# A change to a kernel

A Trainium2 kernel in raw Bass. Each change is traced through the code before it is run; then its result is given, and at the end why.

## The inputs

The reference program's inputs, by name, type and shape:

~~~text
x: float32 [64, 128, 128]
ctx_768: float32 [64, 77, 96]
mask_1x1xSxS2_bk0: bool [1, 1, 128, 77]
L0_xattn_ln_gamma: float32 [128]
L0_xattn_ln_beta: float32 [128]
L0_xattn_Wq: float32 [128, 1024]
L0_xattn_Wkv: float32 [96, 2048]
L0_xattn_Wo: float32 [1024, 128]
L0_xattn_bo: float32 [128]
L0_ffn_ln_gamma: float32 [128]
L0_ffn_ln_beta: float32 [128]
L0_ffn_fc1_q: int32 [128, 512]
L0_ffn_fc1_scales: float32 [1, 512]
L0_ffn_fc1_bias: float32 [512]
L0_ffn_fc2_q: int32 [512, 128]
L0_ffn_fc2_scales: float32 [4, 128]
L0_ffn_fc2_bias: float32 [128]
L1_xattn_Wq: float32 [128, 512]
L1_xattn_Wk: float32 [96, 512]
L1_xattn_Wv: float32 [96, 512]
L1_xattn_Wo: float32 [512, 128]
L1_xattn_bo: float32 [128]
L1_ffn_W1: float32 [512, 128]
L1_ffn_b1: float32 [512]
L1_ffn_W2: float32 [128, 512]
L1_ffn_b2: float32 [128]
L2_xattn_Wq: float32 [128, 1024]
L2_xattn_Wk: float32 [96, 1024]
L2_xattn_Wv: float32 [96, 1024]
L2_xattn_Wo: float32 [1024, 128]
L2_xattn_bo: float32 [128]
L2_ffn_gate_W: float32 [128, 8]
L2_ffn_W1: float32 [8, 128, 64]
L2_ffn_b1: float32 [8, 64]
L2_ffn_W2: float32 [8, 64, 128]
L2_ffn_b2: float32 [8, 128]
L2_ffn_Ws1: float32 [128, 64]
L2_ffn_bs1: float32 [64]
L2_ffn_Ws2: float32 [64, 128]
L2_ffn_bs2: float32 [128]
L2_ffn_route_scale: float32 []
L3_xattn_Wq: float32 [128, 128]
L3_xattn_bq: float32 [128]
L3_xattn_Wk: float32 [96, 128]
L3_xattn_bk: float32 [128]
L3_xattn_Wv: float32 [96, 128]
L3_xattn_bv: float32 [128]
L3_ffn_W1: float32 [8, 128, 512]
L3_ffn_b1: float32 [8, 512]
L3_ffn_W2: float32 [8, 512, 128]
L3_ffn_b2: float32 [8, 128]
L3_ffn_Wr: float32 [128, 8]
L3_ffn_br: float32 [8]
L3_ffn_gamma: float32 [128]
L3_ffn_beta: float32 [128]
~~~

## The kernel

This version passes the check below. Parts that the changes do not touch are left out, as marked.

~~~python
from contextlib import ExitStack
from itertools import islice
import numpy as np
import concourse.bass as bass
import concourse.mybir as mybir
F32 = mybir.dt.float32
F32R = mybir.dt.float32r
BF16 = mybir.dt.bfloat16
ALU = mybir.AluOpType
ACT = mybir.ActivationFunctionType
AX = mybir.AxisListType
ds = bass.ds
P = 128
BATCH = 64
KEYS = 77
CDIM = 96
HEAD = 64
GT = 4
GROUPS = BATCH // GT
GCOLS = GT * KEYS
# ... lines 21 to 24 left out
    def __init__(self, sem, credit=0):
        self.sem, self.credit, self.base = sem, credit, credit
# ... lines 27 to 32 left out
        self.sem, self.base, self.credit, self.total = sem, base, credit, total
    def at(self, n):
        return n + self.base
    def free(self, n):
        return n + 1 + (self.base - self.credit)
def for_groups(eng, body, peel=1):
# ... lines 39 to 41 left out
    for left in range(2 * peel - 1, -1, -1):
        body(GROUPS - 1 - left, 1 - left % 2, left)
def three_passes(eng, out, lhs, rhs, start=True, stop=True):
    eng.matmul(out, lhs[0], rhs[0], start=start, stop=False)
    eng.matmul(out, lhs[0], rhs[1], start=False, stop=False)
    return eng.matmul(out, lhs[1], rhs[0], start=False, stop=stop)
def bc(ap, n):
    return ap.unsqueeze(2).broadcast_to([ap.shape[0], ap.shape[1], n])
class Core:
    def __init__(self, nc, ctx, ins, out):
        self.nc, self.ctx, self.ins, self.out = nc, ctx, ins, out
        self.x = self.sb(ctx, "x", [P, BATCH, P], F32)
        self.ident = self.sb(ctx, "ident", [P, P], F32)
# ... lines 55 to 74 left out
    def sb(self, ctx, name, shape, dt):
        return ctx.enter_context(self.nc.sbuf_tensor(name, shape, dt))
    def bank(self, n):
        if n < 3:
            return self.ps_s[:, n, :]
        if n < 5:
            return self.ps_p[:, n - 3, :]
        return self.ps_t[:, n - 5, :] if n < 7 else self.ps_o[:, :]
# ... lines 83 to 90 left out
        for who, sem, credit in self.credits:
# ... lines 92 to 96 left out
    def step(self, eng, ins):
        ins.then_inc(self.claim.sem, 1)
        self.n += 1
        eng.wait_ge(self.claim.sem, self.claim.at(self.n))
class LayerNorm:
    def __init__(self, core, twice=False, bias=None, dest=None, once=False):
        self.dest = dest or (lambda g, k: core.z[:, k, :])
        self.core, self.twice, self.bias = core, twice, bias
# ... lines 105 to 123 left out
    def pool(self, eng, g, par=0):
        c, n = self.core, 0
        def step(ins):
            nonlocal n
            ins.then_inc(self.rstd_step.sem, 1)
            n += 1
            eng.wait_ge(self.rstd_step.sem, self.rstd_step.at(self.pool_steps * g + n))
# ... lines 131 to 167 left out
        self.core, self.mv, self.rstd = core, core.tail_mv, core.tail_rstd
# ... lines 169 to 195 left out
        c, cols = self.core, ds(GT * g, GT)
# ... lines 197 to 206 left out
    def __init__(self, core, tail, bias=None, dest=None):
        self.core, self.batch, self.bias, self.once = core, tail, bias, False
# ... lines 209 to 233 left out
class Setup(Phase):
# ... lines 235 to 238 left out
        self.core = core
        ctx = core.ctx
        self.scope = ExitStack()
        core.ct_scope = ExitStack()
        ctx.callback(core.ct_scope.close)
        core.ct_hi = core.sb(core.ct_scope, "ct_hi", [CDIM, BATCH * KEYS], F32R)
        core.ct_lo = core.sb(core.ct_scope, "ct_lo", [CDIM, BATCH * KEYS], F32R)
# ... lines 246 to 254 left out
    def cols(self, n):
# ... lines 256 to 274 left out
        eng.affine_select(out=c.ident[:, :], in_=c.ident[:, :], compare_op=ALU.not_equal, fill=1.0,
                          base=0, pattern=[[-1, P]], channel_multiplier=1)\
# ... lines 277 to 312 left out
class CrossAttention(Phase):
    WIN = 8
# ... lines 315 to 317 left out
    STAGES = 5
    PART = 8
    def __init__(self, core, name, heads, wq, wk, wv, wo, bo, before, twice=False,
                 gamma=None, beta=None, mask=None, setup=None, tail=False):
        self.core, self.name, self.heads, self.before = core, name, heads, before
# ... lines 323 to 341 left out
        self.first = self.vuses + H + self.key_plan[-1]
        self.per_window = 2 * H + self.vuses
        self.gcyc = GT * self.uses + 1
        sb, ctx = core.sb, ExitStack()
# ... lines 346 to 351 left out
        self.bias = sb(ctx, n("bias"), [P, P], F32)
# ... lines 353 to 359 left out
        self.zt = sb(ctx, n("zt"), [P, 2, GT * P], F32)
# ... lines 361 to 380 left out
        cl = core.claim
# ... lines 382 to 452 left out
        par, k = i // GT, i % GT
# ... lines 454 to 463 left out
        sem = self.w_loaded.sem
# ... lines 465 to 489 left out
    def store_values(self, eng, w, u):
        block, part = u * 2 // self.quads, (u * 2 % self.quads) // 2
        slot, n = u % self.STAGES, self.value_rows(2 * u)
# ... lines 493 to 505 left out
        n, sem = P * self.full, self.val_in[t % 2].sem
# ... lines 507 to 511 left out
    def project_keys(self, eng, bank, g, h):
        c, cols = self.core, ds(GCOLS * g, GCOLS)
        three_passes(eng, bank[:, 0:GCOLS], [w[:, h, :] for w in (self.mt_hi, self.mt_lo)],
                     [q[:, cols] for q in (c.ct_hi, c.ct_lo)]).then_inc(self.proj_done.sem, 1)
    def project_values(self, eng, bank, w, v):
# ... lines 517 to 521 left out
        cols = [q[:, GT * quad:GT * quad + GT, :].rearrange("c h d -> c (h d)") for q in (self.vo_hi, self.vo_lo)]
# ... lines 523 to 526 left out
        bank = self.core.ps_p[:, place % 2, :]
# ... lines 528 to 546 left out
    def scores(self, eng, t, b, zt, keys, first=False):
# ... lines 548 to 552 left out
        mm = eng.matmul(o, zt, keys[:, h0:h0 + nh, :], start=True, stop=not self.masked)
# ... lines 554 to 570 left out
    def tensor(self, eng):
# ... lines 572 to 574 left out
        def turn_weights(p):
            cols = slice(P * p, P * p + P)
# ... lines 577 to 654 left out
    def copy_values(self, eng, u, bank, w, v):
        unit, n = v // 2, self.value_rows(v)
        slot, turn = unit % self.STAGES, unit // self.STAGES
# ... lines 658 to 664 left out
        u, bank = self.use(w, place), self.core.ps_p[:, place % 2, :]
# ... lines 666 to 669 left out
    def copy_zt(self, eng, par, u, slot):
        c = self.core
        eng.wait_ge(self.t_done.sem, self.t_done.at(u + 1))
        if self.affine:
            eng.activation(self.zt[:, par, :], c.ps_t[:, slot, :], ACT.Identity,
                           scale=self.gb[:, 0:1], bias=self.gb[:, 1:2]).then_inc(self.t_copied.sem, 1)
        else:
            eng.activation(self.zt[:, par, :], c.ps_t[:, slot, :], ACT.Copy)\
               .then_inc(self.t_copied.sem, 1)
# ... lines 679 to 693 left out
    def scalar(self, eng):
        c, H = self.core, self.heads
        eng.wait_ge(self.before.sem, self.before.at(1))
        for p in range(self.pairs + 1):
# ... lines 698 to 703 left out
            if p >= 1:
                eng.wait_ge(self.prod_done.sem, self.prod_done.at(p))
                for s in range(2):
                    for w in range(2):
                        eng.activation((self.mt_hi, self.vo_hi)[w][:, 2 * (p - 1) + s, :],
                                       self.products_bank(p - 1, s)[:, w * P:(w + 1) * P], ACT.Copy,
                                       scale=(HEAD ** -0.5, 1.0)[w]).then_inc(self.hi_done.sem, 1)
# ... lines 711 to 877 left out
    def copy_window(self, eng, w):
        c, cols = self.core, ds(KEYS * self.WIN * w, KEYS * self.WIN)
# ... lines 880 to 883 left out
class Hidden(Phase):
    RING = 4
    row_bias = False
    def setup(self, before, widths, func, ln):
        core = self.core
        self.before, self.widths, self.func = before, widths, func
        self.C = len(widths)
        cl = core.claim
        self.ln = ln
        G, C = GROUPS, self.C
        self.zt_turned = cl("zt_turned", G)
        self.zt_copied = cl("zt_copied", G)
        self.zt_hi_done = cl("zt_hi_done", G)
        self.zt_split = cl("zt_split", G)
        self.hid_done = cl("hid_done", C * G)
        self.act_done = cl("act_done", C * G)
# ... lines 900 to 903 left out
        sb = self.core.sb
        self.zt = sb(ctx, n + "zt", [P, GT * P], F32)
        self.zt_parts = [sb(ctx, f"{n}zt{h}", [P, 2, GT * P], F32R) for h in ("hi", "lo")]
# ... lines 907 to 917 left out
    def hidden(self, eng, g, par, first=False):
        eng.wait_ge(self.zt_split.sem, self.zt_split.at(g + 1))
        z = [p[:, par, :] for p in self.zt_parts]
        for c in range(self.C):
            if c >= self.RING:
                eng.wait_ge(self.act_done.sem, self.act_done.at(self.C * g + c - self.RING + 1))
            elif not first:
                older = max(j for j in range(self.C) if j % self.RING == c)
                eng.wait_ge(self.act_done.sem, self.act_done.at(self.C * (g - 1) + older + 1))
            w = self.widths[c]
            three_passes(eng, self.hbank(c)[0:w, :],
                         [q[:, c * P:c * P + w] for q in self.w1], z).then_inc(self.hid_done.sem, 1)
    def wait_hidden(self, eng, g):
        eng.wait_ge(self.act_done.sem, self.act_done.at(self.C * (g + 1)))
    def output(self, eng, g, par, tiles=range(GT)):
# ... lines 933 to 953 left out
        def step(g, par, left):
            if left > 0:
                self.hidden(eng, g + 1, 1 - par)
                self.turn_gates(eng, g + 1, 1 - par, (0, 1))
            if left > 1:
                self.turn_z(eng, g + 2, par)
            self.output(eng, g, par, (0, 1))
            if left > 0:
                self.turn_gates(eng, g + 1, 1 - par, (2, 3))
            self.output(eng, g, par, (2, 3))
            if left > 0:
                self.turn_gates(eng, g + 1, 1 - par, (4,))
        for_groups(eng, step)
    def copy_zt(self, eng, g, par, first=False):
        if not first:
            eng.wait_ge(self.zt_split.sem, self.zt_split.at(g))
        eng.wait_ge(self.zt_turned.sem, self.zt_turned.at(g + 1))
        src = self.core.bank(5)
        if self.affine is not None:
            ins = eng.activation(self.zt[:, :], src, ACT.Identity, scale=self.affine[:, 0:1],
                                 bias=self.affine[:, 1:2])
        else:
            ins = eng.activation(self.zt[:, :], src, ACT.Copy)
        ins.then_inc(self.zt_copied.sem, 1)
    def activate(self, eng, g, par, first=False):
        eng.wait_ge(self.added.sem, self.added.free(g))
        for c in range(self.C):
            w = self.widths[c]
            eng.wait_ge(self.hid_done.sem, self.hid_done.at(self.C * g + c + 1))
            eng.activation(self.hid[0:w, par, c, :], self.hbank(c)[0:w, :], self.func,
                           bias=self.b1[0:w, c:c + 1]).then_inc(self.act_done.sem, 1)
# ... lines 985 to 988 left out
        def step(g, par, left):
            if left > 0:
                self.activate(eng, g + 1, 1 - par)
            if left > 1:
                self.copy_zt(eng, g + 2, par)
                self.stage_gates(eng, g + 2, par)
# ... lines 995 to 997 left out
    def split_zt(self, eng, g, par):
        eng.wait_ge(self.zt_copied.sem, self.zt_copied.at(g + 1))
        hi, lo = (p[:, par, :] for p in self.zt_parts)
# ... lines 1001 to 1003 left out
    def apply_gates(self, eng, g, par, which=range(5)):
# ... lines 1005 to 1028 left out
        def step(g, par, left):
            if left > 1:
                self.ln.vector_z(eng, g + 2)
            if left > 2:
                self.ln.vector_stats(eng, g + 3)
            if left > 0:
                self.apply_gates(eng, g + 1, 1 - par, (0, 1))
            if left > 1:
                self.split_zt(eng, g + 2, par)
            if left > 0:
                self.apply_gates(eng, g + 1, 1 - par, (2, 3, 4))
            if left > 1:
                self.keep_once(eng, g + 2, par)
            self.add_output(eng, g, par)
# ... lines 1043 to 1053 left out
class SiluFfn(Hidden):
    F = 512
    row_bias = True
    LOW = 32
    def __init__(self, core, before):
        self.core = core
        self.i = {k[len("L0_ffn_"):]: v for k, v in core.ins.items() if k.startswith("L0_ffn_")}
        C = self.F // P
        sb, ctx = core.sb, ExitStack()
        self.affine = sb(ctx, "f0_gb", [P, 2], F32)
        self.b1 = sb(ctx, "f0_b1", [P, C], F32)
        self.bias = sb(ctx, "f0_b2", [P, P], F32)
# ... lines 1066 to 1068 left out
        self.w2 = self.s2 = sb(ctx, "f0_w2", [P, C, P], F32)
        self.w1 = [sb(ctx, f"f0_w1{h}", [P, self.F], F32R) for h in ("hi", "lo")]
# ... lines 1071 to 1102 left out
    def vector(self, eng):
# ... lines 1104 to 1119 left out
        bias = self.bias[:, :].unsqueeze(1).broadcast_to([P, GT, P])
# ... lines 1121 to 1135 left out
class QuantFfn(Phase):
    F = 512
# ... lines 1138 to 1142 left out
        self.core, self.before = core, before
        i = core.ins
        self.src = {k: i["L1_ffn_" + k] for k in ("W1", "b1", "W2", "b2")}
        self.C = C = self.F // P
        sb, ctx = core.sb, ExitStack()
# ... lines 1148 to 1150 left out
        self.b1 = sb(ctx, n("b1"), [P, C], F32)
# ... lines 1152 to 1170 left out
        self.bias = self.row[:, :, :].rearrange("p s b -> p (s b)")
        cl, G = core.claim, GROUPS
        self.loaded = cl("w_loaded", 16 * 3)
        self.chain = Chain(cl("quant_step", 90))
# ... lines 1175 to 1187 left out
        self.hid_done = cl("hid_done", C * G)
        self.act_done = cl("act_done", C * G)
# ... lines 1190 to 1209 left out
        s, sem = self.src, self.loaded.sem
        eng.wait_ge(self.before.sem, self.before.at(1))
        with self.core.nc.allow_non_contiguous_dma("small columns"):
            eng.dma_start(self.w[:, 0], s["W1"].rearrange("(c p) d -> p c d", p=P)).then_inc(sem, 16)
            eng.dma_start(self.w[:, 1], s["W2"].rearrange("p (c h) -> p c h", c=self.C)).then_inc(sem, 16)
            eng.dma_start(self.b1[:, :], s["b1"].rearrange("(c p) -> p c", p=P)).then_inc(sem, 16)
# ... lines 1216 to 1245 left out
        do = lambda ins: self.chain.step(eng, ins)
# ... lines 1247 to 1260 left out
    def vector(self, eng):
        c, C, T = self.core, self.C, self.TILES
        do = lambda ins: self.chain.step(eng, ins)
# ... lines 1264 to 1285 left out
        eng.tensor_scalar(self.wq[:], self.w[:], MAGIC, None, ALU.subtract).then_inc(self.wq_ready.sem, 1)
# ... lines 1287 to 1302 left out
        by, to = self.row[:, 0, :], self.row[:, 1, :]
# ... lines 1304 to 1311 left out
        def range_h(g):
            h = self.h[:, ds(g, 1), :, :].rearrange("p a c t -> p (a c t)")
            eng.wait_ge(self.act_done.sem, self.act_done.at(C * g + C))
            eng.tensor_reduce(self.rng[:, 0, ds(g, 1)], h, AX.X, ALU.max).then_inc(self.ranged.sem, 1)
            eng.tensor_reduce(self.rng[:, 1, ds(g, 1)], h, AX.X, ALU.min, negate=True).then_inc(self.ranged.sem, 1)
        for g in range(3):
            round_z(g, g % 2)
        def step(g, par, left):
            range_h(g)
            if left > 2:
                round_z(g + 3, 1 - par)
        for_groups(eng, step, peel=2)
# ... lines 1324 to 1332 left out
        for first in (1, 2):
# ... lines 1334 to 1342 left out
        def integers(g, par, first=False):
# ... lines 1344 to 1352 left out
        def step(g, par, left):
            if left > 0:
                integers(g + 1, 1 - par)
            if left > 1:
                round_h(g + 2)
            eng.wait_ge(self.out_done.sem, self.out_done.at(g + 1))
            xg = c.x[:, ds(GT * g, GT), :].rearrange("p k d -> p (k d)")
            eng.scalar_tensor_tensor(out=xg, in0=c.bank(7 - 3 * par), scalar=self.sc[:, 1, 4:5], in1=xg,
                                     op0=ALU.mult, op1=ALU.add).then_inc(self.added.sem, 1)
        for_groups(eng, step, peel=2)
# ... lines 1363 to 1368 left out
    def tensor(self, eng):
        c, C = self.core, self.C
# ... lines 1371 to 1386 left out
        def hidden(g, par, first=False):
            eng.wait_ge(self.zqt_ready.sem, self.zqt_ready.at(g + 1))
            for k in range(C):
                if not first:
                    eng.wait_ge(self.act_done.sem, self.act_done.at(C * (g - 1) + k + 1))
                eng.matmul(c.bank(k), self.wt[:, 0, k, :], self.zqt(par),
                           start=True, stop=True).then_inc(self.hid_done.sem, 1)
# ... lines 1394 to 1397 left out
        def step(g, par, left):
            if left > 0:
                hidden(g + 1, 1 - par)
            if left > 2:
                turn_z(g + 3, 1 - par)
        for_groups(eng, step, peel=2)
        eng.wait_ge(self.bias_ready.sem, self.bias_ready.at(1))
        def output(g, par, first=False):
# ... lines 1406 to 1422 left out
    def scalar(self, eng):
        c, C = self.core, self.C
# ... lines 1425 to 1442 left out
        def gelu(g):
            for k in range(C):
                eng.wait_ge(self.hid_done.sem, self.hid_done.at(C * g + k + 1))
                eng.activation(self.h[:, ds(g, 1), k, :].rearrange("p a t -> p (a t)"), c.bank(k), ACT.Gelu,
                               scale=self.sc[:, 0, 4:5], bias=self.b1[:, k:k + 1]).then_inc(self.act_done.sem, 1)
# ... lines 1448 to 1454 left out
        def step(g, par, left):
            if left > 1:
                eng.wait_ge(self.hid_done.sem, self.hid_done.at(C * g + C))
                copy_z(g + 2, par)
            if left > 2:
                shift_z(g + 3, 1 - par)
            if left > 0:
                gelu(g + 1)
        for_groups(eng, step, peel=2)
# ... lines 1464 to 1468 left out
        def integers(g, par, first=False):
# ... lines 1470 to 1479 left out
        def step(g, par, left):
            if left > 0:
                integers(g + 1, 1 - par)
            if left > 2:
                shift_h(g + 3)
        for_groups(eng, step, peel=2)
class TopTwo:
    def __init__(self, core, ctx, name, chain, parts=P, tiles=BATCH):
        sb, self.shape = core.sb, [parts, tiles, 8]
        n = lambda s: f"{name}_{s}"
        self.chain = chain
# ... lines 1491 to 1495 left out
        self.first = sb(ctx, n("first"), [parts, 2, tiles], F32)
# ... lines 1497 to 1504 left out
        do = lambda ins: self.chain.step(eng, ins)
# ... lines 1506 to 1516 left out
class GatedFfn(Hidden):
    E = 8
    H = 64
    RING = 3
    AHEAD = 4
# ... lines 1522 to 1524 left out
    def __init__(self, core, before, attention):
        self.core = core
        i = {k[len("L2_ffn_"):]: v for k, v in core.ins.items() if k.startswith("L2_ffn_")}
        self.i = i
        sb, ctx = core.sb, ExitStack()
        n = lambda s: "f2_" + s
        E, H = self.E, self.H
        self.attention, attention.after = attention, self
        with ExitStack() as beside:
            self.b1 = sb(beside, n("b1"), [P, 5], F32)
            self.gw = sb(beside, n("gate_w"), [P, E], F32)
            self.rs = sb(beside, n("route_scale"), [P, 1], F32)
            self.w1f = sb(beside, n("w1"), [P, 4 * P + H], F32)
# ... lines 1538 to 1609 left out
    def split_weights(self, eng):
        eng.wait_ge(self.loaded.sem, self.loaded.at(16 * self.loads))
        eng.tensor_copy(self.w1[0][:, :], self.w1f[:, :]).then_inc(self.w1_high.sem, 1)
        eng.wait_ge(self.w1_high.sem, self.w1_high.at(1))
        eng.tensor_tensor(self.w1[1][:, :], self.w1f[:, :], self.w1[0][:, :].bitcast(F32), ALU.subtract)\
           .then_inc(self.w1_split.sem, 1)
    def make_selector(self, eng):
# ... lines 1617 to 1620 left out
        eng.tensor_copy(self.select[:, :, :], bc(self.pick[:, :], self.H)).then_inc(self.select_step.sem, 1)
# ... lines 1622 to 1637 left out
    def turn_z(self, eng, g):
        c = self.core
        eng.wait_ge(self.ln.z_ready.sem, self.ln.z_ready.at(GT * g + GT))
        if 0 < g < self.AHEAD:
            eng.wait_ge(self.zt_hi_done.sem, self.zt_hi_done.at(g))
# ... lines 1643 to 1647 left out
    def logits(self, eng, g):
        use = self.logit_use(g)
        eng.wait_ge(self.zt_copied.sem, self.zt_copied.at(g + 1))
# ... lines 1651 to 1655 left out
    def turn_gates(self, eng, g):
# ... lines 1657 to 1659 left out
        eng.wait_ge(self.zt_hi_done.sem, self.zt_hi_done.at(last + 1))
# ... lines 1661 to 1672 left out
    def wait_hidden(self, eng, g):
        eng.wait_ge(self.act_done.sem, self.act_done.at(5 * g + 5))
        eng.wait_ge(self.rows_copied.sem, self.rows_copied.at(2 * g + 2))
        eng.wait_ge(self.ring_taken.sem, self.ring_taken.at(self.gate_use(g, 3) + 1))
    def tensor(self, eng):
# ... lines 1678 to 1683 left out
        eng.wait_ge(self.w1_split.sem, self.w1_split.at(1))
# ... lines 1685 to 1714 left out
    def copy_zt(self, eng, g):
        src = self.core.bank(5)
        if g >= 2:
            eng.wait_ge(self.zt_split.sem, self.zt_split.at(g - 1))
            eng.wait_ge(self.ring_done.sem, self.ring_done.at(self.logit_use(g - 2) + 1))
        if g >= self.AHEAD:
            eng.wait_ge(self.hid_done.sem, self.hid_done.at(5 * (g - self.AHEAD) + 5))
        eng.wait_ge(self.zt_turned.sem, self.zt_turned.at(g + 1))
        eng.activation(self.zt[:, g % 2, :], src, ACT.Copy).then_inc(self.zt_copied.sem, 1)
        eng.activation(self.zt_parts[0][:, g % self.AHEAD, :], src, ACT.Copy).then_inc(self.zt_hi_done.sem, 1)
    def copy_gates(self, eng, g):
# ... lines 1726 to 1730 left out
        eng.activation(self.gate_rows[0:2 * E, g % 2, :], src, ACT.Copy).then_inc(self.rows_copied.sem, 1)
        eng.activation(self.hid[self.H:self.H + 2 * E, g % 2, 4, :], src, ACT.Copy)\
           .then_inc(self.rows_copied.sem, 1)
    def exponentials(self, eng, n):
        score = self.score[:, n % 2].rearrange("p b e -> p (b e)")
        eng.wait_ge(self.ring_taken.sem, self.ring_taken.at(self.logit_use(2 * n + 1) + 1))
        eng.activation(score, score, ACT.Exp, scale=-1.0).then_inc(self.exp_ready.sem, 1)
# ... lines 1738 to 1759 left out
    def split_zt(self, eng, g):
        slot = g % self.AHEAD
        hi, lo = (p[:, slot, :] for p in self.zt_parts)
        eng.wait_ge(self.zt_hi_done.sem, self.zt_hi_done.at(g + 1))
        eng.tensor_tensor(lo, self.zt[:, g % 2, :], hi.bitcast(F32), ALU.subtract).then_inc(self.zt_split.sem, 1)
# ... lines 1765 to 1779 left out
    def weigh(self, eng, n):
# ... lines 1781 to 1790 left out
        hi, lo = (self.gates[:, n % 2, :, s, :] for s in range(2))
# ... lines 1792 to 1796 left out
    def apply_gates(self, eng, g, j):
        use = self.gate_use(g, j)
        h = self.hid[:, g % 2, j, :]
        eng.wait_ge(self.act_done.sem, self.act_done.at(5 * g + j + 1))
        eng.wait_ge(self.ring_done.sem, self.ring_done.at(use + 1))
        eng.tensor_tensor(h, self.ring_bank(use), h, ALU.mult).then_inc(self.ring_taken.sem, 1)
    def vector(self, eng):
        c = self.core
        eng.wait_ge(self.before.sem, self.before.at(1))
        eng.memset(self.w2[self.H:P, 4, :], 0.0).then_inc(self.w2_clear.sem, 1)
# ... lines 1807 to 1826 left out
        for g in range(GROUPS):
# ... lines 1828 to 1846 left out
            eng.wait_ge(self.added.sem, self.added.at(g + 1))
# ... lines 1848 to 1854 stand in the diff
        i = {k[len("L3_xattn_"):]: v for k, v in core.ins.items() if k.startswith("L3_xattn_")}
        self.i = i
        sb, ctx = core.sb, ExitStack()
# ... lines 1858 to 1861 left out
        self.wkp = [sb(ctx, n("wk" + h), [CDIM, P], F32R) for h in ("hi", "lo")]
        self.wvp = [sb(ctx, n("wv" + h), [CDIM, P], F32R) for h in ("hi", "lo")]
# ... lines 1864 to 1894 left out
    def sync(self, eng):
        i, sem = self.i, self.loaded.sem
        eng.wait_ge(self.before.sem, self.before.at(1))
        with self.core.nc.allow_non_contiguous_dma("small columns"):
            for dst, src in ((self.wq, i["Wq"]), (self.wk, i["Wk"]), (self.wv, i["Wv"]),
                             (self.bq, i["bq"].unsqueeze(1)), (self.bk, i["bk"].unsqueeze(1)),
                             (self.bias, i["bv"].partition_broadcast(P))):
                eng.dma_start(dst[:, :], src).then_inc(sem, 16)
    def gpsimd(self, eng):
        eng.wait_ge(self.before.sem, self.before.at(1))
        self.routed.clear(eng)
# ... lines 1906 to 1921 stand in the diff
        c = self.core
        eng.wait_ge(self.before.sem, self.before.at(1))
        eng.wait_ge(self.w_ready.sem, self.w_ready.at(1))
        def prepare(g, par, first=False):
            cols = ds(GCOLS * g, GCOLS)
# ... lines 1927 to 1933 left out
            for b, w in ((1, self.wkp), (2, self.wvp)):
                three_passes(eng, c.bank(b)[:, 0:GCOLS], [q[:, :] for q in w], ct).then_inc(self.made.sem, 1)
# ... lines 1936 to 1959 left out
        def step(g, par, left):
            if left > 0:
                prepare(g + 1, 1 - par)
            if left < GROUPS - 2:
                means(g - 2)
            eng.wait_ge(self.probs_ready.sem, self.probs_ready.at(g + 1))
            for k in range(GT):
                mm = eng.transpose(c.bank(6)[0:KEYS, k * P:(k + 1) * P],
                                   self.e[:, par, k * KEYS:(k + 1) * KEYS], c.ident[:, :])
            mm.then_inc(self.pt_turned.sem, 1)
            if left > 0:
                scores(g + 1, 1 - par)
            eng.wait_ge(self.pt_copied.sem, self.pt_copied.at(g + 1))
            eng.wait_ge(self.copied.sem, self.copied.at(5 * g + 5))
            eng.wait_ge(self.added.sem, self.added.at(g))
            for k in range(GT):
                mm = eng.matmul(c.bank(7)[:, k * P:(k + 1) * P], self.pt[:, par, k, :], self.v[:, par, k, :],
                                start=True, stop=True)
            mm.then_inc(self.out_done.sem, 1)
# ... lines 1979 to 1982 left out
    def scalar(self, eng):
# ... lines 1984 to 1986 left out
        def prepare(g, par):
            for n in range(5):
                eng.wait_ge(self.made.sem, self.made.at(5 * g + n + 1))
                dst, src, bias = ((self.zt[:, par], c.bank(0), None),
# ... lines 1991 to 2004 left out
        def step(g, par, left):
            if left > 0:
                prepare(g + 1, 1 - par)
            eng.wait_ge(self.pt_turned.sem, self.pt_turned.at(g + 1))
            eng.activation(self.pt[:, par].rearrange("p k t -> p (k t)"), c.bank(6)[0:KEYS, :], ACT.Copy)\
               .then_inc(self.pt_copied.sem, 1)
            if left > 0:
                exponentials(g + 1, 1 - par)
        for_groups(eng, step)
    def softmax_front(self, eng, g, par):
# ... lines 2015 to 2019 left out
        eng.tensor_tensor(self.e[:, par].rearrange("p (k s) -> p k s", k=GT), s,
                          bc(self.stat[:, 0, :], KEYS), ALU.subtract).then_inc(self.shifted.sem, 1)
    def softmax_back(self, eng, g, par):
# ... lines 2023 to 2028 left out
        eng.tensor_tensor(e, e, bc(self.stat[:, 2, :], KEYS), ALU.mult).then_inc(self.probs_ready.sem, 1)
# ... lines 2030 to 2043 left out
        def step(g, par, left):
            if left > 1:
                eng.wait_ge(self.made.sem, self.made.at(5 * g + 6))
                self.ln.vector_z(eng, g + 2)
            if left > 0:
                self.softmax_front(eng, g + 1, 1 - par)
            eng.wait_ge(self.out_done.sem, self.out_done.at(g + 1))
            eng.wait_ge(self.ln.bias_added.sem, self.ln.bias_added.at(g + 1))
            xg = c.x[:, ds(GT * g, GT), :].rearrange("p k d -> p (k d)")
            eng.tensor_tensor(xg, c.bank(7), xg, ALU.add).then_inc(self.added.sem, 1)
            if left > 0:
                self.softmax_back(eng, g + 1, 1 - par)
            eng.wait_ge(self.added.sem, self.added.at(g + 1))
            self.tail.vector(eng, g)
# ... lines 2058 to 2061 left out
class RoutedFfn(Phase):
    E = 8
    F = 512
# ... lines 2065 to 2070 stand in the diff
        self.i = {k[len("L3_ffn_"):]: v for k, v in core.ins.items() if k.startswith("L3_ffn_")}
        sb, ctx, E, F = core.sb, ExitStack(), self.E, self.F
# ... lines 2073 to 2081 stand in the diff
            self.br = sb(beside, n("br"), [P, E], F32)
            self.gamma = sb(beside, n("gamma"), [P, P], F32)
# ... lines 2084 to 2096 stand in the diff
        self.yr = sb(ctx, n("y_rstd"), [P, 2, GT], F32)
        self.z = sb(ctx, n("z"), [P, 2, GT, P], F32)
        self.y = sb(ctx, n("y"), [P, 2, GT, P], F32)
        self.chain = Chain(core.claim("route_step", 60))
        with ExitStack() as early:
            self.top = TopTwo(core, early, n("top"), self.chain, BATCH, 1)
# ... lines 2103 to 2122 stand in the diff
        self.choice_ready = cl("choice_ready", 1)
        self.choice_done = cl("choice_done", 1)
# ... lines 2125 to 2127 left out
        self.exp_ready = cl("exp_ready", 2)
        self.routed = cl("gates_ready", 1)
# ... lines 2130 to 2141 stand in the diff
        self.y_stats = cl("y_stats", GT * G)
        self.y_seen = cl("stats_seen", G)
# ... lines 2144 to 2148 left out
        self.y_pool = cl("y_pool", 3 * G, credit=2, owner="gpsimd")
        self.done = cl("phase_done", 1)
# ... lines 2151 to 2156 stand in the diff
            eng.dma_start(c.out[b].rearrange("b t d -> t b d"), c.x[:, b, :]).then_inc(self.stored.sem, 16)
        eng.wait_ge(self.stored.sem, self.stored.at(16 * 8))
    def clear(self, eng):
# ... lines 2160 to 2187 stand in the diff
        eng.wait_ge(self.before.sem, self.before.at(1))
# ... lines 2189 to 2209 left out
    def tensor(self, eng):
        c, C, F, U, A = self.core, self.C, self.F, self.U, self.AHEAD
# ... lines 2212 to 2227 left out
        one = c.ident[0:BATCH, 0:BATCH]
        for n in range(4):
            eng.matmul(c.bank(3)[:, n * BATCH:(n + 1) * BATCH],
# ... lines 2231 to 2283 stand in the diff
        for_groups(eng, step)
# ... lines 2285 to 2294 stand in the diff
        eng.wait_ge(self.exp_go.sem, self.exp_go.at(2))
        w = self.choice[:, 1:2]
        eng.activation(w, w, ACT.Exp).then_inc(self.exp_ready.sem, 1)
        def gelu(u, j):
            eng.wait_ge(self.biased.sem, self.biased.at(u + 1))
            h = self.h[:, j % 4, :]
# ... lines 2301 to 2320 stand in the diff
    def vector(self, eng):
        c, U, E, F, A = self.core, self.U, self.E, self.F, self.AHEAD
        do = lambda ins: self.chain.step(eng, ins)
# ... lines 2324 to 2328 left out
        def make_z(g, par, tiles=range(GT)):
            for k in tiles:
                col = ds(GT * g + k, 1)
                eng.tensor_scalar(self.z[:, par, k, :], c.x[:, col, :].rearrange("p a d -> p (a d)"),
                                  self.batch.mean_of(GT * g + k), self.batch.rstd_of(GT * g + k), ALU.subtract, ALU.mult)\
                   .then_inc(self.zb_ready.sem, 1)
# ... lines 2335 to 2350 stand in the diff
        eng.scalar_tensor_tensor(out=self.zmean[:, :], in0=c.bank(3)[:, 0:BATCH], scalar=-1.0 / P,
# ... lines 2352 to 2354 left out
        sc, tmp = self.score[:, 0, :], self.top.tmp[:, 0, :]
        red = self.top.first[:, 0, 0:1]
# ... lines 2357 to 2366 left out
        self.top.vector(eng, self.score[:, :, :])
        best, first = self.top.best[:, :, 0], self.top.first[:, :, 0]
        one = [o[:, 0, :] for o in self.top.one]
# ... lines 2370 to 2376 stand in the diff
        do(eng.tensor_tensor(w1, w1, w0, ALU.mult))
        for o, w in zip(one, (w0, w1)):
            do(eng.tensor_scalar(o, o, w, None, ALU.mult))
        do(eng.tensor_tensor(tmp, one[0], one[1], ALU.add))
        eng.sem_inc(self.choice_ready.sem, 1)
# ... lines 2382 to 2395 stand in the diff
            eng.wait_ge(self.out_done.sem, self.out_done.at(g + 1))
# ... lines 2397 to 2409 left out
        def y_norm(g, par, tiles):
            eng.wait_ge(self.y_rstd.sem, self.y_rstd.at(2 * g + 2))
            for k in tiles:
                y = self.y[:, par, k, :]
                eng.tensor_scalar(y, y, self.mv[:, k, 0:1], self.yr[:, par, k:k + 1], ALU.subtract, ALU.mult)\
                   .then_inc(self.y_normed.sem, 1)
        stage_experts(0, 0)
        eng.wait_ge(self.late_loaded.sem, self.late_loaded.at(16))
        for u in range(A):
            add_b1(u, u)
        def step(g, par, left, first=False, second=False):
# ... lines 2421 to 2428 stand in the diff
                    y_sum(g - 1, old, second)
                    eng.wait_ge(self.y_ready.sem, self.y_ready.at(g))
                if j == 0 and left > 0:
                    stage_experts(g + 1, old)
                if j in (0, 1) and left > 0:
# ... lines 2434 to 2441 stand in the diff
                    y_norm(g - 1, old, range(2 * j - 12, 2 * j - 10))
        step(0, 0, 2, True)
        step(1, 1, 2, second=True)
        with eng.Fori(1, GROUPS // 2 - 1) as i:
# ... lines 2446 to 2536 left out
~~~

## The check

Each version is built for the chip and then run in the instruction-level simulator with its race detector on. The run must end, and the outputs must be finite and agree with the reference within bounds. A version can fail by a data race, a semaphore race, a deadlock, NaN or inf, wrong values, a read of memory that it has not written, or a refusal by the build. The simulator fills memory that was never written with NaN and refuses most reads of bytes that still belong to an earlier tile. The race detector takes semaphore waits and drains, with what follows from them, as order. Queue order serves between TensorE's matmuls and transposes, except in the row-tile case below; on another engine it does not order a compute instruction's write after an earlier compute instruction's read, whatever the distance. It also counts as data races, when nothing orders them, two engines on one PSUM bank and 32-partition quadrant, reads included; two matmuls from different row tiles of one tiling mode into one bank and quadrant; and two Pool instructions in which different Q7 cores both read or both write the same 16 partitions, the cores being counted from each operand's start partition. A wait on an engine's compute instruction covers its earlier compute instructions. Most reads of SBUF or PSUM bytes last written under another tensor's name are refused, padding included.

## Change 1, to the kernel above

~~~diff
--- before.py
+++ after.py
@@ -1848,7 +1848,6 @@
             self.tail.vector(eng, g)
         eng.sem_inc(self.done.sem, 1)
 class WideAttention(Phase):
-    SPLIT_FROM = 3
     MEANS_BANK = 1
     def __init__(self, core, before, gated):
         self.core, self.before = core, before
@@ -1906,16 +1905,9 @@
         eng.wait_ge(self.loaded.sem, self.loaded.at(16 * 6))
         self.ln.pool_bias(eng, 0)
         self.ln.pool_bias(eng, 1)
-        def step(g):
+        with eng.Fori(0, GROUPS - 2) as g:
             self.ln.pool_bias(eng, g + 2)
             self.tail.pool(eng, g)
-        with eng.Fori(0, self.SPLIT_FROM) as g:
-            step(g)
-        with eng.Fori(0, self.routed.E) as e:
-            step(e + self.SPLIT_FROM)
-            self.routed.split_w1(eng, e)
-        with eng.Fori(self.SPLIT_FROM + self.routed.E, GROUPS - 2) as g:
-            step(g)
         self.tail.pool(eng, GROUPS - 2)
         self.tail.pool(eng, GROUPS - 1)
     def tensor(self, eng):
@@ -2065,6 +2057,7 @@
     U = 2 * GT
     AHEAD = 3
     HIDDEN_BANKS = (0, 1, 4, 5)
+    SLOTS = U
     def __init__(self, core, before, wide):
         self.core, self.before = core, before
         self.wide, self.batch, wide.routed = wide, wide.tail, self
@@ -2073,9 +2066,8 @@
         n = lambda s: "f3_" + s
         self.C = C = F // P
         with ExitStack() as beside:
-            self.w1 = [sb(beside, n("w1" + h), [P, E * F], F32R) for h in ("hi", "lo")]
-            self.w2 = sb(beside, n("w2"), [P, E * C * P], F32)
-            self.b1 = sb(beside, n("b1"), [P, E * F], F32)
+            self.w2 = sb(beside, n("w2"), [P, E, F], F32)
+            self.b1 = sb(beside, n("b1"), [P, E, C], F32)
             self.b2 = sb(beside, n("b2"), [P, P], F32)
             self.by_expert_g = sb(beside, n("by_expert_g"), [P, 2, GT], F32)
             self.wr = sb(beside, n("wr"), [P, E], F32)
@@ -2084,13 +2076,12 @@
             self.beta = sb(beside, n("beta"), [P, P], F32)
             self.ones = sb(beside, n("ones"), [P, P], F32)
             self.rank = sb(beside, n("rank"), [BATCH, E], F32)
-            self.wf = sb(beside, n("wf"), [P, E * F], F32)
         wide.scope.close()
         core.ct_scope.close()
         self.mr = sb(ctx, n("mean_rstd"), [P, BATCH], F32)
         self.zmean = sb(ctx, n("zmean"), [P, BATCH], F32)
         self.weight = sb(ctx, n("weight"), [P, BATCH, 2], F32)
-        self.offset = sb(ctx, n("offset"), [P, BATCH, 2], mybir.dt.int32)
+        self.expert = sb(ctx, n("expert"), [P, BATCH, 2], mybir.dt.int32)
         self.by_expert = sb(ctx, n("by_expert"), [E, BATCH], F32)
         self.st = sb(ctx, n("y_stats"), [P, GT, 6], F32)
         self.mv = sb(ctx, n("y_mean_var"), [P, GT, 2], F32)
@@ -2103,20 +2094,17 @@
             self.score = sb(early, n("score"), [BATCH, 1, E], F32)
             self.choice = sb(early, n("choice"), [BATCH, 4], F32)
         self.top.rank = self.rank
-        self.zt = sb(ctx, n("zt"), [P, GT * P], F32)
-        self.ztp = [sb(ctx, n("zt" + h), [P, 2, GT * P], F32R) for h in ("hi", "lo")]
+        self.zt = sb(ctx, n("zt"), [P, 2, GT * P], F32)
+        self.w1 = sb(ctx, n("w1"), [P, self.SLOTS, F], F32)
         self.h = sb(ctx, n("h"), [P, 4, F], F32)
-        self.ht = sb(ctx, n("ht"), [P, 2, F], F32)
         ctx.close()
         cl, G, NU = core.claim, GROUPS, 2 * BATCH
-        self.w1_loaded = cl("w1_loaded", 16)
+        self.w1_in = [cl(f"w1_in{j}", 16 * GROUPS) for j in range(self.SLOTS)]
         self.loaded = cl("small_loaded", 16 * 5)
         self.rows_clear = cl("rows_clear", 2)
         self.late_loaded = cl("late_loaded", 16)
         self.w2_loaded = cl("w2_loaded", 16)
         self.const_done = cl("rank_ready", 1)
-        self.w1_high = cl("w1_high", self.E)
-        self.w1_split = cl("w1_split", self.E)
         self.biased = cl("biased", NU)
         self.mr_ready = cl("mr_ready", 1)
         self.means_done = cl("t_done", 1)
@@ -2130,12 +2118,9 @@
         self.zb_ready = cl("zb_ready", GT * G)
         self.zt_turned = cl("zt_turned", G)
         self.zt_copied = cl("zt_copied", G)
-        self.zt_hi_done = cl("zt_hi_done", G)
-        self.zt_split = cl("zt_split", G)
         self.hid_done = cl("hid_done", NU)
         self.act_done = cl("act_done", NU)
-        self.h_turned = cl("gate_turned", NU)
-        self.h_copied = cl("h_copied", NU)
+        self.h_scaled = cl("h_scaled", NU)
         self.bg_ready = cl("gate_staged", G)
         self.out_done = cl("out_done", G)
         self.y_ready = cl("added", G, credit=2, owner="vector")
@@ -2151,6 +2136,9 @@
     def sync(self, eng):
         self.load(eng)
         c = self.core
+        eng.wait_ge(self.routed.sem, self.routed.at(1))
+        for u in range(2 * BATCH):
+            self.fetch_w1(eng, u)
         for q in range(8):
             eng.wait_ge(self.y_pool.sem, self.y_pool.at(3 * (2 * q + 2)))
             b = slice(8 * q, 8 * q + 8)
@@ -2160,28 +2148,30 @@
         eng.memset(self.b2[:, :], 0.0).then_inc(self.rows_clear.sem, 1)
         eng.memset(self.by_expert_g[:, :, :], 0.0).then_inc(self.rows_clear.sem, 1)
         self.top.gpsimd(eng, self.const_done)
-    def split_w1(self, eng, e):
-        cols = ds(self.F * e, self.F)
-        eng.wait_ge(self.w1_loaded.sem, self.w1_loaded.at(16))
-        eng.tensor_copy(self.w1[0][:, cols], self.wf[:, cols]).then_inc(self.w1_high.sem, 1)
-        eng.wait_ge(self.w1_high.sem, self.w1_high.at(e + 1))
-        eng.tensor_tensor(self.w1[1][:, cols], self.wf[:, cols], self.w1[0][:, cols].bitcast(F32), ALU.subtract)\
-           .then_inc(self.w1_split.sem, 1)
+    def expert_of(self, eng, u):
+        return eng.value_load(self.expert[0:1].rearrange("p b s -> p (b s)")[:, ds(u, 1)],
+                              min_val=0, max_val=self.E - 1)
+    def fetch_w1(self, eng, u):
+        slot = u % self.SLOTS
+        e = self.expert_of(eng, u)
+        if u >= self.SLOTS:
+            eng.wait_ge(self.hid_done.sem, self.hid_done.at(u - self.SLOTS + 1))
+        eng.dma_start(self.w1[:, slot, :], self.i["W1"].rearrange("e d f -> d e f")[:, ds(e, 1), :]
+                      .rearrange("d e f -> d (e f)")).then_inc(self.w1_in[slot].sem, 16)
     def load(self, eng):
         i, sem = self.i, self.loaded.sem
         eng.wait_ge(self.wide.before.sem, self.wide.before.at(1))
         ld = lambda dst, src: eng.dma_start(dst, src).then_inc(sem, 16)
-        eng.dma_start(self.wf[:, :].rearrange("d (e f) -> d e f", e=self.E), i["W1"].rearrange("e d f -> d e f"))\
-           .then_inc(self.w1_loaded.sem, 16)
         eng.wait_ge(self.rows_clear.sem, self.rows_clear.at(2))
         ld(self.b2[0:self.E, :], i["b2"])
         ld(self.wr[:, :], i["Wr"])
         ld(self.br[:, :], i["br"].partition_broadcast(P))
         ld(self.gamma[:, :], i["gamma"].partition_broadcast(P))
         ld(self.beta[:, :], i["beta"].partition_broadcast(P))
-        eng.dma_start(self.b1[:, :], i["b1"].rearrange("e f -> (e f)").partition_broadcast(P))\
-           .then_inc(self.late_loaded.sem, 16)
-        eng.dma_start(self.w2[:, :].rearrange("p (a d) -> p a d", d=P),
+        with self.core.nc.allow_non_contiguous_dma("a bias to each partition"):
+            eng.dma_start(self.b1[:, :, :], i["b1"].rearrange("e (c p) -> p e c", p=P))\
+               .then_inc(self.late_loaded.sem, 16)
+        eng.dma_start(self.w2[:, :, :].rearrange("p e (c d) -> p (e c) d", d=P),
                       i["W2"].rearrange("e (c p) d -> p (e c) d", p=P)).then_inc(self.w2_loaded.sem, 16)
     def gpsimd(self, eng):
         c = self.core
@@ -2231,53 +2221,44 @@
                        self.choice[:, n:n + 1].broadcast_to([BATCH, P]), one, start=True, stop=True)
         eng.transpose(c.bank(4)[0:self.E, 0:BATCH], self.top.tmp[:, 0, :], one)\
            .then_inc(self.choice_done.sem, 1)
-        def hidden(u, j, par):
-            off = eng.value_load(self.offset[0:1].rearrange("p b s -> p (b s)")[:, ds(u, 1)],
-                                 min_val=0, max_val=F * (self.E - 1))
-            k = j // 2
+        def hidden(u, j, g, par):
+            k, slot = j // 2, j % self.SLOTS
             o = c.bank(self.HIDDEN_BANKS[j % 4])
-            three_passes(eng, o, [q[:, par, k * P:(k + 1) * P] for q in self.ztp],
-                         [q[:, ds(off, F)] for q in self.w1]).then_inc(self.hid_done.sem, 1)
-        def turn(u, j):
-            eng.wait_ge(self.act_done.sem, self.act_done.at(u + 1))
-            for k in range(C):
-                mm = eng.transpose(c.bank(2 + j % 2)[:, k * P:(k + 1) * P],
-                                   self.h[:, j % 4, k * P:(k + 1) * P], c.ident[:, :])
-            mm.then_inc(self.h_turned.sem, 1)
+            eng.wait_ge(self.w1_in[slot].sem, self.w1_in[slot].at(16 * (g + 1)))
+            for q in range(C):
+                mm = eng.matmul(o[:, q * P:(q + 1) * P], self.w1[:, slot, q * P:(q + 1) * P],
+                                self.zt[:, par, k * P:(k + 1) * P], start=True, stop=True)
+            mm.then_inc(self.hid_done.sem, 1)
         def output(u, j, g, par):
             k, s = j // 2, j % 2
-            off = eng.value_load(self.offset[0:1].rearrange("p b s -> p (b s)")[:, ds(u, 1)],
-                                 min_val=0, max_val=F * (self.E - 1))
+            e = self.expert_of(eng, u)
             o = c.bank(6 + par)[:, k * P:(k + 1) * P]
             if j == 0:
                 eng.wait_ge(self.bg_ready.sem, self.bg_ready.at(g + 1))
             if s == 0:
                 eng.matmul(o, self.by_expert_g[:, par, k:k + 1].broadcast_to([P, P]), self.b2[:, :],
                            start=True, stop=False)
-            eng.wait_ge(self.h_copied.sem, self.h_copied.at(u + 1))
+            eng.wait_ge(self.h_scaled.sem, self.h_scaled.at(u + 1))
             for q in range(C):
-                mm = eng.matmul(o, self.ht[:, s, q * P:(q + 1) * P], self.w2[:, ds(off + q * P, P)],
+                mm = eng.matmul(o, self.h[:, j % 4, q * P:(q + 1) * P],
+                                self.w2[:, ds(e, 1), q * P:(q + 1) * P].rearrange("p e d -> p (e d)"),
                                 start=False, stop=(s == 1 and q == C - 1))
             if j == U - 1:
                 mm.then_inc(self.out_done.sem, 1)
         eng.wait_ge(self.routed.sem, self.routed.at(1))
         eng.wait_ge(self.w2_loaded.sem, self.w2_loaded.at(16))
-        eng.wait_ge(self.w1_split.sem, self.w1_split.at(self.E))
-        eng.wait_ge(self.zt_split.sem, self.zt_split.at(1))
+        eng.wait_ge(self.zt_copied.sem, self.zt_copied.at(1))
         for u in range(self.AHEAD):
-            hidden(u, u, 0)
-        turn(0, 0)
+            hidden(u, u, 0, 0)
         def step(g, par, left):
             for j in range(U):
                 u = U * g + j
                 if j < U - A:
-                    hidden(u + A, j + A, par)
+                    hidden(u + A, j + A, g, par)
                 elif left > 0:
                     if j == U - A:
-                        eng.wait_ge(self.zt_split.sem, self.zt_split.at(g + 2))
-                    hidden(u + A, j + A - U, 1 - par)
-                if j < U - 1 or left > 0:
-                    turn(u + 1, (j + 1) % U)
+                        eng.wait_ge(self.zt_copied.sem, self.zt_copied.at(g + 2))
+                    hidden(u + A, j + A - U, g + 1, 1 - par)
                 output(u, j, g, par)
                 if j == 2 and left > 0:
                     turn_z(g + 1, 1 - par)
@@ -2285,10 +2266,12 @@
     def scalar(self, eng):
         c, U, A = self.core, self.U, self.AHEAD
         eng.wait_ge(self.before.sem, self.before.at(1))
-        def copy_zt(g, par):
+        def copy_zt(g, par, first=False):
+            if not first:
+                eng.wait_ge(self.hid_done.sem, self.hid_done.at(U * (g - 1)))
             eng.wait_ge(self.zt_turned.sem, self.zt_turned.at(g + 1))
-            eng.activation(self.zt[:, :], c.bank(6 + par), ACT.Copy).then_inc(self.zt_copied.sem, 1)
-        copy_zt(0, 0)
+            eng.activation(self.zt[:, par, :], c.bank(6 + par), ACT.Copy).then_inc(self.zt_copied.sem, 1)
+        copy_zt(0, 0, True)
         sc = self.score[:, 0, :]
         eng.wait_ge(self.exp_go.sem, self.exp_go.at(1))
         eng.activation(sc, sc, ACT.Exp).then_inc(self.exp_ready.sem, 1)
@@ -2301,20 +2284,21 @@
             eng.activation(h, h, ACT.Gelu).then_inc(self.act_done.sem, 1)
         def scaled(u, j):
             w = self.weight[:, :, :].rearrange("p b s -> p (b s)")[:, ds(u, 1)]
-            eng.wait_ge(self.h_turned.sem, self.h_turned.at(u + 1))
-            eng.activation(self.ht[:, j % 2, :], c.bank(2 + j % 2), ACT.Copy, scale=w)\
-               .then_inc(self.h_copied.sem, 1)
+            eng.wait_ge(self.act_done.sem, self.act_done.at(u + 1))
+            h = self.h[:, j % 4, :]
+            eng.activation(h, h, ACT.Copy, scale=w).then_inc(self.h_scaled.sem, 1)
         eng.wait_ge(self.routed.sem, self.routed.at(1))
-        for u in range(A):
+        gelu(0, 0)
+        for u in range(1, A):
             gelu(u, u)
-        scaled(0, 0)
+            scaled(u - 1, u - 1)
         def step(g, par, left):
             for j in range(U):
                 u = U * g + j
-                if j < U - 1 or left > 0:
-                    scaled(u + 1, j + 1)
                 if j < U - A or left > 0:
                     gelu(u + A, j + A)
+                if j < U - A + 1 or left > 0:
+                    scaled(u + A - 1, j + A - 1)
                 if j == 2 and left > 0:
                     copy_zt(g + 1, 1 - par)
         for_groups(eng, step)
@@ -2335,16 +2319,7 @@
         def stage_experts(g, par):
             eng.tensor_copy(self.by_expert_g[0:E, par], self.by_expert[:, ds(GT * g, GT)])\
                .then_inc(self.bg_ready.sem, 1)
-        def split_high(g, par):
-            eng.wait_ge(self.zt_copied.sem, self.zt_copied.at(g + 1))
-            eng.tensor_copy(self.ztp[0][:, par], self.zt[:, :]).then_inc(self.zt_hi_done.sem, 1)
-        def split_low(g, par):
-            eng.wait_ge(self.zt_hi_done.sem, self.zt_hi_done.at(g + 1))
-            eng.tensor_tensor(self.ztp[1][:, par], self.zt[:, :], self.ztp[0][:, par].bitcast(F32),
-                              ALU.subtract).then_inc(self.zt_split.sem, 1)
         make_z(0, 0)
-        split_high(0, 0)
-        split_low(0, 0)
         eng.wait_ge(self.means_done.sem, self.means_done.at(1))
         do(eng.tensor_scalar(self.zmean[:, :], c.bank(self.wide.MEANS_BANK)[:, BANK - BATCH:BANK], 1.0 / P, None,
                              ALU.mult))
@@ -2370,7 +2345,7 @@
         w0, w1 = self.choice[:, 0:1], self.choice[:, 1:2]
         do(eng.tensor_tensor(w1, best[:, 1:2], best[:, 0:1], ALU.subtract))
         eng.sem_inc(self.exp_go.sem, 1)
-        do(eng.tensor_scalar(self.choice[:, 2:4], first, -float(F), float(E * F), ALU.mult, ALU.add))
+        do(eng.tensor_scalar(self.choice[:, 2:4], first, -1.0, float(E), ALU.mult, ALU.add))
         eng.wait_ge(self.exp_ready.sem, self.exp_ready.at(2))
         do(eng.tensor_scalar(w0, w1, 1.0, None, ALU.add))
         do(eng.reciprocal(w0, w0))
@@ -2382,14 +2357,15 @@
         eng.wait_ge(self.choice_done.sem, self.choice_done.at(1))
         for n in range(2):
             do(eng.tensor_copy(self.weight[:, :, n], c.bank(3)[:, n * BATCH:(n + 1) * BATCH]))
-            do(eng.tensor_copy(self.offset[:, :, n], c.bank(3)[:, (n + 2) * BATCH:(n + 3) * BATCH]))
+            do(eng.tensor_copy(self.expert[:, :, n], c.bank(3)[:, (n + 2) * BATCH:(n + 3) * BATCH]))
         do(eng.tensor_copy(self.by_expert[:, :], c.bank(4)[0:E, 0:BATCH]))
         eng.sem_inc(self.routed.sem, 1)
         def add_b1(u, j):
-            off = eng.value_load(self.offset[0:1].rearrange("p b s -> p (b s)")[:, ds(u, 1)],
-                                 min_val=0, max_val=F * (self.E - 1))
+            e = self.expert_of(eng, u)
             eng.wait_ge(self.hid_done.sem, self.hid_done.at(u + 1))
-            eng.tensor_tensor(self.h[:, j % 4, :], c.bank(self.HIDDEN_BANKS[j % 4]), self.b1[:, ds(off, F)], ALU.add)\
+            eng.tensor_tensor(self.h[:, j % 4, :].rearrange("p (c t) -> p c t", t=P),
+                              c.bank(self.HIDDEN_BANKS[j % 4]).rearrange("p (c t) -> p c t", t=P),
+                              bc(self.b1[:, ds(e, 1), :].rearrange("p e c -> p (e c)"), P), ALU.add)\
                .then_inc(self.biased.sem, 1)
         def y_sum(g, par, first=False):
             flat = lambda a: a[:, par].rearrange("p k d -> p (k d)")
@@ -2421,8 +2397,6 @@
             old = 1 - par
             for j in range(U):
                 u = U * g + j
-                if j == 4 and left > 0:
-                    split_low(g + 1, old)
                 if j < U - A or left > 0:
                     add_b1(u + A, j + A)
                 if j == 0 and not first:
@@ -2434,8 +2408,6 @@
                     make_z(g + 1, old, range(2 * j, 2 * j + 2))
                 if j == 2 and not first:
                     y_statistics(g - 1, old)
-                if j == 3 and left > 0:
-                    split_high(g + 1, old)
                 if j == 4 and not first:
                     y_aggregate(g - 1)
                 if j in (6, 7) and not first:
~~~

### Trace

1. The hunks, in order:
- `WideAttention` loses `SPLIT_FROM`; its Pool loop becomes `Fori(0, GROUPS - 2)` with no `split_w1`.
- `SLOTS = U` (8) is added.
- Beside buffers: `w1` hi/lo and `wf` go; `w2` becomes [P, E, F], `b1` [P, E, C].
- `offset` becomes `expert`.
- After the `early` scope, `zt` grows to [P, 2, 512], `w1` [P, 8, 512] is new, and `ztp` and `ht` go.
- Semaphores: `w1_in[0..7]` and `h_scaled` come; `w1_loaded`, `w1_high`, `w1_split`, `zt_hi_done`, `zt_split`, `h_turned`, `h_copied` go.
- `sync` fetches W1 for each use.
- TensorE: `hidden` yields the transposed layout, `turn` goes, `output` reads `h`.
- ScalarE: `copy_zt` writes `zt[:, par]`; `scaled` works in place.
- VectorE: both splits go, the choice arithmetic changes, `add_b1` broadcasts per partition.

2. Pool loop. g = 0..13 calls `pool_bias(g + 2)`, which reaches 15, and `tail.pool(g)`; 14 and 15 follow. The old loops covered 3 + 8 + 3 = 14 trips. The counts agree.

3. Expert number. Old: -512·first + 4096. New: -first + 8, the same quotient by F, in 0..7, matching `max_val=self.E - 1`. `expert` is written through `do(...)`, which waits on each step, and only then does `sem_inc(self.routed.sem, 1)` run. `sync` and TensorE both wait `routed` before `value_load`. Closed.

4. W1 fetch. u = 0..7 fill slots 0..7. u = 8 waits `hid_done.at(1)`, which covers the matmuls that read slot 0. u = 127 waits `hid_done.at(120)`, for use 119 in slot 7. `hidden` in group g waits 16(g+1), and 16 fetches per slot give 256 = `16 * GROUPS`. Could two DMAs fill one count? Fetch u+8 leaves only after `hidden(u)` has passed its wait, so one is in flight per semaphore. The size-1 regrouping of a non-adjacent dimension has the form of QuantFfn's `self.h[:, ds(g, 1), k, :].rearrange("p a t -> p (a t)")`.

5. Mathematics. `hidden` forms w1[d, 128 f].T @ zt[d, t] = [f, t] in four 128-column pieces of one 2 KiB bank, each started and stopped by itself. `b1` as "p e c" matches f = c·128 + p. `output` uses h[f, t] as the stationary operand against w2[f, d] of chunk q. Layouts agree.

6. `h` and hidden banks. `add_b1(4)` writes `h` slot 0, which output(0) read. TensorE issues output(0) before hidden(4), and matmuls complete in order, so `hid_done.at(5)` covers it. hidden(4) into bank 0 follows output(0), which waited `h_scaled.at(1)`, hence `biased` of use 0. The ring closes.

7. ScalarE order. Prologue: gelu 0, 1, scaled 0, gelu 2, scaled 1. Trip j = 0: gelu 3, scaled 2. At the last group j = 5 scales use 127; j = 6 and 7 do nothing. All 128 uses are covered. `scaled` waits `act_done` for its own use. No cycle: output(u) needs scaled(u), whose inputs come from hidden work issued earlier.

8. Steady-state `zt`. `copy_zt(2, 0)` waits `hid_done.at(8)`, the end of group 0's reads of slot 0. `copy_zt(15, 1)` waits `at(112)`, the end of group 13. Reuse between groups closes.

9. Where does the first `zt` live? The code opens `with ExitStack() as early:` and allocates `self.top`, `score` ([64, 1, 8]) and `choice` ([64, 4]) there. The block ends, the scope closes, and only then comes `self.zt = sb(ctx, n("zt"), [P, 2, GT * P], F32)`. The freed bytes are the next to be handed out after `y`, so `zt` lies over the router's temporaries. These take some tens of bytes per tensor per partition, well inside `zt[:, 0]`, 2048 bytes long.

10. How did the old code live with this overlay? Its `zt` for group 0 was short-lived: ScalarE `copy_zt(0, 0)`, then VectorE `split_high(0, 0)` waiting `zt_copied.at(1)`, then `split_low(0, 0)`. Both came before the routing instructions in the same vector function. Afterwards the values lived in `ztp`, beyond the first 2048 bytes, so the router could use the overlay.

11. The new order. VectorE runs `make_z(0, 0)` and goes directly to `means_done`, `zmean`, then the routing on `score`, `top.tmp`, `top.first`, `choice`. The wait for `zt_copied` went with the splits. ScalarE's `copy_zt(0, 0, True)` writes `zt[:, 0]` after `zt_turned`. Does another wait put VectorE's first score writes after it? The first ScalarE result that the printed vector code waits for is `exp_ready`, and ScalarE's first exponential is applied to a `score` that VectorE must already have written, before `exp_go`. On TensorE the only printed waits for `zt_copied` are the ones before `hidden`, after `routed`. Lines 2212 to 2227 and 2357 to 2366 are left out; the printed lines show no order. So ScalarE's write of `zt[:, 0]` and VectorE's write of `score` touch the same bytes unordered.

12. Even in the favourable timing, `hidden(0)` waits `routed`, so the router has by then overwritten part of `zt[0:64, 0]`. Its matmul would read bytes last written as `score` or `top`, which the simulator refuses. This comes later than the unordered writes.

13. Space. Tensors after `early` went from 2048 + 8192 + 8192 + 4096 = 22528 to 4096 + 16384 + 8192 = 28672 bytes, while the beside area shrank by far more. ctx is about 39 KB against 39424 bytes of `ct_hi`/`ct_lo` plus the wide attention's own buffers. No refusal follows. The first W1 write comes after `routed`, so older users of those bytes are finished.

14. Forecast. The ring, counts and layouts hold. The fault is the longer life of `zt[:, 0]` over the `early` scope, with the removed `zt_copied` wait. Met first is the unordered pair of writes by ScalarE and VectorE; the refused read in `hidden(0)` is next and stands on every schedule. An unseen ordering line would turn the result into the latter. A data race is expected.

Verdict before the run: it fails with a data race (chance of passing: 6 in 100).

### Result

The version failed with a data race.

~~~text
RaceCondition: Single-core race (core 0)
WRITE(f3_score) without proper synchronization with prior op WRITE(f3_zt) which is Activation instruction #2554, but this WRITE is only synchronized with Activation instructions through #2553.
Prior Instruction I-6913 : ACT Activation wait:S[zt_turned]>=65 out=[dt.float32@f3_zt_set:[[1024, 128], [1, 512]]] in=[dt.float32@ps_t_set+512:[[1024, 128], [1, 512]], 0, 1, 0] func=ActivationFunctionType.Copy  update:S[zt_copied]++1
Current Instruction I-13050 : DVE TensorTensor wait:S[logit_done]>=1 out=[dt.float32@f3_score_set:[[8, 64], [1, 8]]] in=[dt.float32@ps_p_set+512:[[1024, 64], [1, 8]], dt.float32@f3_br_set:[[8, 64], [1, 8]]] op=AluOpType.add  update:S[route_step]++1
~~~

## Trying a fix

Steps 9 to 11 found this: Activation #2554 is `copy_zt(0, 0, True)` writing `f3_zt`, while the VectorE write of `f3_score` is synchronized only through #2553. `zt` needs bytes outside `early`; `w1` may take those, because `fetch_w1` follows `routed`. A wait alone would leave step 12.

~~~diff
--- before.py
+++ after.py
@@ -2089,4 +2089,5 @@
         self.z = sb(ctx, n("z"), [P, 2, GT, P], F32)
         self.y = sb(ctx, n("y"), [P, 2, GT, P], F32)
+        self.zt = sb(ctx, n("zt"), [P, 2, GT * P], F32)
         self.chain = Chain(core.claim("route_step", 60))
         with ExitStack() as early:
@@ -2095,5 +2096,4 @@
             self.choice = sb(early, n("choice"), [BATCH, 4], F32)
         self.top.rank = self.rank
-        self.zt = sb(ctx, n("zt"), [P, 2, GT * P], F32)
         self.w1 = sb(ctx, n("w1"), [P, self.SLOTS, F], F32)
         self.h = sb(ctx, n("h"), [P, 4, F], F32)
~~~

`zt` is now live beside the router's tensors, so neither the racing writes nor the overwritten read in `hidden(0)` remains. The bytes of `early` pass to `w1`, whose DMAs wait for `routed`, after `exp_ready`, `choice_done` and the chain. The final layout and its total stay as they were; only the temporaries move up by 4096 bytes, likely still over the freed `ct_hi`. The remaining risk is a later fault that the early stop hid. Chance of passing: 86 in 100.

The patched version passed the check.

The run confirms that the order and space hold with `zt` allocated before `early`; the patched version was not run on a chip. The patch cures the fault and adds no wait. It keeps the whole change and gives up only the sharing of bytes between `zt` and the router's temporaries, which `w1` now shares. Taking those temporaries from `ctx` is another place to mend. The `ct_hi` placement in the forecast is a guess, marked likely.

## Why change 1 failed

The rule, from the scope code and the message: a tensor that lives through routing needs bytes outside `early`. Before the change, `split_high(0, 0)` ordered the copy before routing, and `ztp` kept group 0's operand. A chip would be harmed too: the Trainium skill's architecture page says that engines synchronise only through semaphores, and router results written after `exp_ready` overwrite the copied `zt` anyway.

The trace in hindsight. The forecast was right. Step 11 decided it, on the overlay found in step 9 and the old protection described in step 10. Step 11 rested partly on left-out lines for the missing order, and the message settles that doubt: the score write waits `logit_done`, and with all its waits VectorE is still not ordered behind the copy. Step 12's refused read was not run, since the race came first; by the code it is likely on every schedule, and the patched version does not have it, because `zt` is allocated before `early` opens. Steps 2 to 8 agree with the patched version, which keeps those lines, and the totals of step 13 stand, since only the order of allocation moved.

To carry over. When a change deletes a staging copy and makes its source buffer the long-lived operand, check which closed allocation scopes that buffer overlays, and whether the deleted block held the only wait that ordered the overlay's writers.
